# A change to a kernel

A Trainium2 kernel in raw Bass. Each change is traced through the code before it is run; then its result is given, and at the end why.

## The inputs

The reference program's inputs, by name, type and shape:

~~~text
L0_attn_x: float32 [4, 512, 256]
L0_attn_wq_codes: float32 [256, 2048]
L0_attn_wq_scales: float32 [8, 2048]
L0_attn_bq: float32 [2048]
L0_attn_wk_codes: float32 [256, 2048]
L0_attn_wk_scales: float32 [8, 2048]
L0_attn_bk: float32 [2048]
L0_attn_wv_codes: float32 [256, 2048]
L0_attn_wv_scales: float32 [8, 2048]
L0_attn_bv: float32 [2048]
L0_attn_wo_codes: float32 [2048, 256]
L0_attn_wo_scales: float32 [64, 256]
L0_attn_bo: float32 [256]
L0_ffn_router_w: float32 [64, 256]
L0_ffn_router_bias: float32 [64]
L0_ffn_gate_w: float32 [64, 64, 256]
L0_ffn_up_w: float32 [64, 64, 256]
L0_ffn_down_w: float32 [64, 256, 64]
L0_ffn_sh_gate_w: float32 [2, 256, 256]
L0_ffn_sh_up_w: float32 [2, 256, 256]
L0_ffn_sh_down_w: float32 [2, 256, 256]
~~~

## The kernel

This version passes the check below. Parts that the changes do not touch are left out, as marked.

~~~python
from contextlib import ExitStack
import numpy as np
import concourse.bass as bass
from concourse import mybir
F32 = mybir.dt.float32
F32R = mybir.dt.float32r
I32 = mybir.dt.int32
BF16 = mybir.dt.bfloat16
F16 = mybir.dt.float16
ACT = mybir.ActivationFunctionType
ALU = mybir.AluOpType
X = mybir.AxisListType.X
P = 128
D = 256
DC = D // P
# ... lines 16 to 19 left out
F = 64
CAP = 32
# ... lines 22 to 26 left out
EG = 4
NG = E // EG
# ... lines 29 to 66 left out
    def at(self, offset, name, shape, dt=F32):
        size = int(np.prod(shape[1:])) * (2 if dt in (BF16, F16) else 4)
        assert offset + size <= self.end, (name, offset, size, self.end)
        return self.nc.alloc_sbuf_tensor_at(name, shape, dt, offset=self.base + offset)
# ... lines 71 to 83 left out
def macaron_layer(nc, a, out):
    rows = nc.dram_tensor("rows", (N, ROW), F32).ap()
    zrows = [nc.dram_tensor(f"zrows{n}", (K * N + NG * P, D), F32).ap() for n in range(2)]
    with ExitStack() as ctx:
# ... lines 88 to 90 left out
        for k in range(2):
            xT.append(m.keep(f"xT{k}", [P, DC, N], F32R))
            xh.append(nc.alloc_sbuf_tensor_at(f"xh{k}", [P, DC, 2 * N], F16, offset=nc.sbuf_base - 4 * DC * N))
        ident, twice = m.keep("ident", [P, P]), m.keep("twice", [P, P])
        down_t = m.keep("down_t", [P, N // 2])
        rank_w = m.keep("rank_w", [P, P], BF16)
        selj = m.keep("selj", [E, EG, NG])
# ... lines 98 to 105 left out
        rw = m.keep("rw", [P, DC, 2 * E], F32R)
        pick = m.keep("pick", [P, E])
        gw = [m.keep(f"gw{k}", [P, DC, SH], F32R) for k in range(2)]
        uw = [m.keep(f"uw{k}", [P, DC, SH], F32R) for k in range(2)]
# ... lines 110 to 119 left out
        first = m.keep("first", [P, CAP])
        cand = m.keep("cand", [E, 2 * CAP])
        top = m.keep("top", [E, CAP])
# ... lines 123 to 140 left out
        A, Bm, C0, Dm, Em, Fm, SIZE = 0, 16384, 47104, 71680, 97344, 113728, 121920
# ... lines 142 to 154 left out
        z = [m.at(Bm + 4096 * s, f"z{s}", [P, 4 * D]) for s in range(ZS)]
        z_place = [Bm + 4096 * s for s in range(7)] + [Em + 4096 * s for s in range(3)] + [Fm, Fm + 4096] \
            + [A + 4096 * s for s in range(4)]
        zl = [m.at(o, f"zl{i}", [P, 4 * D]) for i, o in enumerate(z_place)]
        oT = [[m.at(Bm + 16384 + 4096 * s + 2048 * k, f"oT{k}_{s}", [P, S], F16) for k in range(2)] for s in range(2)]
        axn = m.at(Bm + 24576, "axn", [P, 4, D])
        sil = [m.at(C0 + 2048 * k, f"sil{k}", [P, CH]) for k in range(2)]
        hid = [m.at(C0 + 4096 + 2048 * k, f"hid{k}", [P, CH]) for k in range(2)]
        hT = [m.at(C0 + 8192 + 8192 * k, f"hT{k}", [P, SM, CH], F32R) for k in range(2)]
        h = [m.at(C0 + 2048 * s, f"h{s}", [P, 2, S], F16) for s in range(4)]
        pT = [m.at(C0 + 8192 + 8192 * s, f"pT{s}", [P, 2 * 4, S], F16) for s in range(2)]
        pr = [m.at(Em + 2048 * s, f"pr{s}", [P, S]) for s in range(4)]
        v = [[m.at(Em + 8192 + 4096 * s + 2048 * k, f"v{k}_{s}", [P, 4, 2 * HD], F16) for k in range(2)] for s in range(2)]
        keys = m.at(Dm + 4096, "keys", [P, N // 2])
        maskT = m.at(Dm + 10240, "maskT", [P, N // 2], BF16)
        shares = [m.at(Dm + 512 * t, f"shares{t}", [P, P]) for t in range(4)]
# ... lines 171 to 178 stand in the diff
        qT = [[m.at(Dm + 4096 * s + 2048 * k, f"qT{k}_{s}", [P, S], F16) for k in range(2)] for s in range(2)]
        kT = [[m.at(Dm + 8192 + 4096 * s + 2048 * k, f"kT{k}_{s}", [P, S], F16) for k in range(2)] for s in range(2)]
        vs = [m.at(Dm + 16384 + 2048 * s, f"vs{s}", [P, 2, 2 * HD]) for s in range(2)]
        junk = [m.at(Dm + 20480 + 1024 * s, f"junk{s}", [P, S], BF16) for s in range(2)]
        xn = [m.at((Fm, Fm + 4096, Em, Em + 4096)[s], f"xn{s}", [P, 4, D]) for s in range(4)]
        raw_cs = m.at(Fm, "raw_cs", [P, 2, 4, D])
        raw_g = m.at(C0 + 8192, "raw_g", [P, DC, SH])
        raw_u = m.at(C0 + 12288, "raw_u", [P, DC, SH])
        raw_d = m.at(C0 + 16384, "raw_d", [P, SM, D])
        raw_r = m.at(Dm + 8192, "raw_r", [P, DC, E])
        rank_f = m.at(Dm, "rank_f", [P, P])
        gate0, gate1, up0, up1, tb0, tb1, rl0, rl1 = m.banks(("gate0", "gate1", "up0", "up1", "tb0", "tb1", "rl0", "rl1"))
# ... lines 191 to 202 stand in the diff
        q = dict(zip(names.split(), sems))
        def several(name, count):
            group = [nc.alloc_semaphore(name=f"{name}{s}") for s in range(count)]
            sems.extend(group)
            return group
        x_in, rows_out, raw_in, xg_in = several("x_in", 4), several("rows_out", 4), several("raw_in", RAWS[0]), several("xg_in", XGS)
        z_out, z_in, zl_in, zeroed, bv_in = several("z_out", YS), several("z_in", ZS), several("zl_in", NT), several("zeroed", 2), several("bv_in", 2)
        p_turned = [several(f"p_turned{s}_", 4) for s in range(2)]
        @ctx.callback
        def _():
            nc.clear_and_free_semaphores(sems)
            nc.all_engine_barrier()
        block = ctx.enter_context(nc.Block())
        CONSTS, PACE, QK_AT = 12, 5, 9
        shared = ((raw_r, [rw[:, :, k * E:(k + 1) * E] for k in range(2)], "in_r"), (raw_g, [t[:] for t in gw], "in_g"),
                  (raw_u, [t[:] for t in uw], "in_u"), (raw_d, [t[:] for t in dw], "in_d"))
# ... lines 219 to 237 left out
        def gate_up_of(G, k, e):
            part = raw_at(G)[:, k * 2 * EG * F:(k + 1) * 2 * EG * F]
            return part.rearrange("p (w e f) -> p w e f", w=2, e=EG)[:, :, e, :]
        def down_of(G, e):
            return raw_at(G)[e % 2 * F:(e % 2 + 1) * F, 4 * D + e // 2 * D:4 * D + (e // 2 + 1) * D]
# ... lines 243 to 247 left out
        def _(pe):
# ... lines 249 to 262 left out
            def warm_y(lap, n):
                pe.wait_ge(q["y_sb"], NG * (lap + 1))
                keep_warm(rl1, n)
            def turn(C):
# ... lines 267 to 269 left out
                elif C == 4:
                    pe.wait_ge(q["y_sb"], NG)
# ... lines 272 to 281 left out
                for h in range(2):
                    if 0 < C < 4:
                        pe.wait_ge(q["lo_done"], 2 * (C - 1) + h + 1)
                    for t in range(2):
                        for d in range(DC):
                            ins = pe.transpose(turn_bank(C)[h][:, d * 2 * P + t * P:d * 2 * P + (t + 1) * P],
                                               xn_of(C)[:, 2 * h + t, d * P:(d + 1) * P], ident[:])
                    ins.then_inc(q["xt_turned"], 1)
            def router(C):
# ... lines 291 to 296 left out
                for d in range(DC):
                    for k, u in enumerate(xT):
                        ins = pe.matmul(rl[c % 2][:], rw[:, d, :], u[:, d, (C % NCH) * CH:(C % NCH + 1) * CH],
                                        start=(d == 0 and k == 0), stop=(d == DC - 1 and k == 1))
                ins.then_inc(q["lgT_done"], 1)
            def logits(C):
                c = chunk_of(C)
                pe.wait_ge(q["lgT_sb"], c + 1)
                pe.wait_ge(q["pick_ready"], 1)
                for t in range(4):
                    ins = pe.matmul(rl[c % 2][:, t * E:(t + 1) * E], lgT[:, t * P:(t + 1) * P], pick[:], start=True, stop=True)
                ins.then_inc(q["lg_done"], 1)
            def gate_up(n):
                lap, ch, mi = n // 16, n // SM % NCH, n % SM
                if n == 0:
                    pe.wait_ge(q["p_lo"], 3)
                elif n == 16:
                    pe.wait_ge(q["exp_done"], 4 * U)
                elif n == 17:
                    pe.wait_ge(q["v_sum"], U)
                if n % SM == 0:
# ... lines 318 to 324 stand in the diff
                    for d in range(DC):
                        ins = mm3(pe, bank[bank_of(n)][:], [u[:, d, mi * P:(mi + 1) * P] for u in wt],
                                  [u[:, d, ch * CH:(ch + 1) * CH] for u in xT], d == 0, d == DC - 1)
                ins.then_inc(q["gu_done"], 1)
            def expert_sums(c):
                pe.wait_ge(q["sum_ready"], 3)
                for t in range(4):
                    pe.wait_ge(zl_in[4 * (c - NCH) + t], 32)
                    for k in range(K):
                        pe.matmul(tb[t // 2][:, (t % 2) * D:(t % 2 + 1) * D], shares[t][:], zl[4 * (c - NCH) + t][:, k * D:(k + 1) * D],
                                  start=False, stop=False)
            def down(c):
                lap, final = c // NCH, c == 2 * NCH - 1
                if not final:
                    pe.wait_ge(q["hlo_done"], SM * (c + 1))
                if c == 0:
# ... lines 341 to 357 left out
            def turn_mask(lap):
                pe.wait_ge(q["mask_ready"], NCH * (lap + 1))
                pe.wait_ge(q["sh_done"], NCH * (lap + 1))
                for i in range(NT // 2):
                    ins = pe.transpose(rl[i // 4][:, (i % 4) * P:(i % 4 + 1) * P],
                                       mask[:, 2 * i:2 * i + 2, :].rearrange("p a e -> p (a e)"), ident[:])
# ... lines 364 to 371 left out
            def candidates(lap):
                pe.wait_ge(q["first_done"], lap + 1)
                for b in range(2):
                    ins = pe.matmul(rl0[0:E, b * CAP:(b + 1) * CAP], ident[:, b * E:(b + 1) * E], first[:],
                                    start=True, stop=True)
                ins.then_inc(q["cand_done"], 1)
            def table(lap):
                pe.wait_ge(q["top_done"], lap + 1)
                for j in range(EG):
                    ins = pe.matmul(rl1[j * CAP:(j + 1) * CAP, 0:NG], top[:], selj[:, j, :], start=True, stop=True)
                ins.then_inc(q["tab_done"], 1)
            def turn_expert(G):
                pe.wait_ge(xg_in[G % XGS], 16 * (G // XGS + 1))
                if G % NG == 0:
                    pe.wait_ge(q["hid_ready"], 16 * (G // NG) + AMID[0])
                pe.wait_ge(q["sb_x"], G)
                for k in range(DC):
                    ins = pe.transpose(b_x[:, k * P:(k + 1) * P], xg[G % XGS][:, k * P:(k + 1) * P], ident[:])
                ins.then_inc(q["turned"], 1)
            def expert_in(G):
                s = G % 2
                pe.wait_ge(*raw_landed(G))
# ... lines 394 to 420 stand in the diff
                b0, h = 2 * batch_of(u) * S, u % 2
                for d in range(DC):
                    ins = mm3(pe, bank[:], [t[:, 2 * n + d, h * HD:(h + 1) * HD] for t in w[pair_of(u) % 2]],
                              [t[:, d, b0:b0 + S] for t in xh], d == 0, d == DC - 1)
                return ins
            def queries(u):
                if u % (2 * B) == 0:
                    pe.wait_ge(q["aw_ready"], 4 * pair_of(u) + 1)
                if u < 2 * B:
                    pe.wait_ge(q["lo_done"], 2 * (4 + batch_of(u)) + 2)
                if u > 0:
                    pe.wait_ge(q["q_lo"], u)
                project(b_p0, 0, u).then_inc(q["q_done"], 1)
            def keys_of(u):
                if u % (2 * B) == 0:
                    pe.wait_ge(q["aw_ready"], 4 * pair_of(u) + 2)
# ... lines 437 to 441 left out
            def norm_qk(p):
                pe.wait_ge(q["qk_squared"], p + 1)
                if p == 0:
                    pe.wait_ge(q["ehid_done"], QK_AT)
# ... lines 446 to 451 left out
            def norm(p):
                pe.wait_ge(q["squared"], p + 1)
                if p == 0:
                    pe.wait_ge(q["ehid_done"], NG)
# ... lines 456 to 460 left out
            def values(n):
# ... lines 462 to 473 left out
                for t in range(2):
                    t0 = 2 * batch_of(n) * S + (2 * (n % 2) + t) * P
                    for d in range(DC):
                        ins = mm3(pe, b_v[:, t * D:(t + 1) * D], [u[:, d, t0:t0 + P] for u in xh],
                                  [u[:, 4 + d, :] for u in w[pair_of(n) % 2]], d == 0, d == DC - 1)
# ... lines 479 to 538 left out
            gate_up(2)
            logits(3)
            gate_up(3)
            turn_mask(0)
            rank(0)
            gate_up(4)
            gate_up(5)
            down(0)
            candidates(0)
            gate_up(6)
            table(0)
            gate_up(7)
            gate_up(8)
            turn_expert(0)
            turn_expert(1)
            expert_in(0)
# ... lines 555 to 621 stand in the diff
            gate_up(12)
            norm(0)
            warm_down(2, 6)
            gate_up(13)
            down(2)
            warm_y(0, 8)
            gate_up(14)
            turn(4)
            gate_up(15)
            keys_of(0)
            queries(0)
            values(0)
            queries(1)
            keys_of(1)
            scores(0, 0)
            scores(0, 1)
# ... lines 638 to 875 left out
            gate_up(20)
            turn(11)
            warm_out(9)
            router(11)
            logits(11)
            gate_up(21)
            turn_mask(1)
            rank(1)
            gate_up(22)
            down(4)
            gate_up(23)
            candidates(1)
            keep_warm(rl1, 9)
            table(1)
            gate_up(24)
            warm_down(5, 4)
# ... lines 892 to 961 stand in the diff
            down(6)
            gate_up(29)
            warm_y(1, 5)
            gate_up(30)
            gate_up(31)
            down(7)
        @block.scalar
        def _(act):
            def job(j):
                src, (hi, lo), sem = shared[j]
                act.wait_ge(q[sem], 16)
                act.activation(hi, src[:], ACT.Copy).then_inc(q["p_hi"], 1)
            def zero_out(piece):
                n = K * N // ZPIECES[0]
                act.wait_ge(q["chain"], 1)
                act.dma_start(zrows[0][piece * n:(piece + 1) * n, :].rearrange("(p a r) d -> p a (r d)", p=P, r=4),
                              zero[:].unsqueeze(1).broadcast_to([P, n // P // 4, 4 * D])).then_inc(zeroed[0], 16)
# ... lines 979 to 990 left out
            def high(C):
                for h in range(2):
                    qd = 2 * (C % 4) + h
                    act.wait_ge(q["xt_turned"], 2 * C + h + 1)
                    if 4 <= C < 8:
                        act.activation(halves_of(C, h)[0], turn_bank(C)[h][:].rearrange("p (c t) -> p c t", c=DC), ACT.Copy,
                                       scale=2.0).then_inc(q["hi_done"], 1)
                        continue
                    act.activation(xT[0][:, :, qd * 2 * P:(qd + 1) * 2 * P],
                                   turn_bank(C)[h][:].rearrange("p (c t) -> p c t", c=DC), ACT.Copy).then_inc(q["hi_done"], 1)
            def silu(n):
# ... lines 1002 to 1006 left out
                act.activation(sil[n % 2][:], gate[bank_of(n)][:], ACT.Silu).then_inc(q["sil_done"], 1)
            def hidden_high(n):
# ... lines 1009 to 1013 left out
                act.activation(hT[0][:, n % SM, :], hid[n % 2][:], ACT.Copy).then_inc(q["hhi_done"], 1)
            def logits_out(C):
# ... lines 1016 to 1020 left out
                    act.wait_ge(q["lg_done"], c)
                act.activation(lgT[:], rl[c % 2][:], ACT.Copy).then_inc(q["lgT_sb"], 1)
            def exp_weights(lap):
                act.wait_ge(q["sh_done"], NCH * (lap + 1))
                act.activation(ex[:], ex[:], ACT.Exp).then_inc(q["exp_done_w"], 1)
            def mask_out(lap):
                for b in range(2):
                    act.wait_ge(q["maskT_done"], 2 * lap + b + 1)
                    act.activation(maskT[:, b * 512:(b + 1) * 512], rl[b][:], ACT.Copy).then_inc(q["maskT_sb"], 1)
            def gathered(G):
                s = G % 2
                act.wait_ge(q["turned"], G + 1)
                if G >= 2:
                    act.wait_ge(q["act_done"], G - 1)
                act.activation(xgT[s][:], b_x.rearrange("p (k t) -> p k t", k=DC), ACT.Copy).then_inc(q["sb_x"], 1)
            def expert_silu(G):
# ... lines 1037 to 1048 stand in the diff
                if G >= YS:
                    act.wait_ge(z_out[G % YS], 16 * (G // YS))
                act.activation(y[G % YS][:], b_y, ACT.Copy, scale=ws[:, G % NG:G % NG + 1]).then_inc(q["y_sb"], 1)
            def queries(u):
                act.wait_ge(q["q_done"], u + 1)
                act.wait_ge(q["qk_ready"], pair_of(u) + 1)
                if u >= 2:
                    act.wait_ge(q["s_done"], 4 * (u - 1))
                act.activation(qT[u % 2][0][:], b_p0[:], ACT.Identity, bias=bqs[:, pair_of(u) % 2, u % 2:u % 2 + 1]
                               ).then_inc(q["q_hi"], 1)
            def keys_of(u):
                act.wait_ge(q["k_done"], u + 1)
                act.wait_ge(q["qk_ready"], pair_of(u) + 1)
                if u >= 2:
                    act.wait_ge(q["s_done"], 4 * (u - 1))
                act.activation(kT[u % 2][0][:], b_p1[:], ACT.Identity, bias=bks[:, pair_of(u) % 2, u % 2:u % 2 + 1]
                               ).then_inc(q["k_hi"], 1)
            def values(n):
                g, half = n // 2, n % 2
# ... lines 1068 to 1070 left out
                act.activation(v[g % 2][0][:, 2 * half:2 * half + 2, :].rearrange("p t f -> p (t f)"),
                               vs[half][:].rearrange("p t f -> p (t f)"), ACT.Copy).then_inc(q["v_hi"], 1)
# ... lines 1073 to 1082 left out
            def probs_high(u, i):
# ... lines 1084 to 1089 left out
                act.activation(h[n % 4][:, 0, :], pr[n % 4][:], ACT.Copy).then_inc(q["p_high"], 1)
            def outputs(u):
# ... lines 1092 to 1094 left out
                act.activation(oT[u % 2][0][:], b_o[:], ACT.Copy, scale=2.0 ** -OBITS).then_inc(q["o_hi"], 1)
# ... lines 1096 to 1146 left out
            silu(3)
            mask_out(0)
            hidden_high(2)
            hidden_high(3)
            zero_out(2)
            zero_out(3)
            exp_weights(0)
            silu(4)
            silu(5)
            hidden_high(4)
            hidden_high(5)
            silu(6)
            silu(7)
            gathered(0)
            gathered(1)
            expert_silu(0)
# ... lines 1163 to 1169 stand in the diff
            gathered(4)
            expert_out(0)
# ... lines 1172 to 1200 stand in the diff
            gathered(11)
            expert_silu(10)
# ... lines 1203 to 1233 stand in the diff
            squares(0)
            silu(12)
            hidden_high(11)
            silu(13)
            normalise(4)
            hidden_high(12)
            hidden_high(13)
            high(4)
            silu(14)
            squares_qk(1)
            silu(15)
            hidden_high(14)
            hidden_high(15)
            keys_of(0)
            queries(0)
            queries(1)
# ... lines 1250 to 1476 left out
            normalise(11)
            hidden_high(18)
            high(11)
            silu(19)
            silu(20)
            logits_out(11)
            exp_weights(1)
            mask_out(1)
            silu(21)
            hidden_high(19)
            hidden_high(20)
            silu(22)
            silu(23)
            hidden_high(21)
            hidden_high(22)
            hidden_high(23)
# ... lines 1493 to 1519 stand in the diff
            gathered(24)
# ... lines 1521 to 1564 stand in the diff
            silu(28)
            silu(29)
            hidden_high(28)
            hidden_high(29)
            silu(30)
            silu(31)
            hidden_high(30)
            hidden_high(31)
        @block.vector
        def _(dve):
            own = Chain(dve, q["chain"])
            def low_job(j):
                src, (hi, lo), sem = shared[j]
                dve.wait_ge(q["p_hi"], j + 1)
                dve.tensor_tensor(lo, src[:], f32(hi), ALU.subtract).then_inc(q["p_lo"], 1)
            def statistics(C):
# ... lines 1581 to 1583 left out
                elif C < 8:
                    dve.wait_ge(q["x_added"], 2 * (C - 4) + 2)
                    if C < 6:
                        dve.wait_ge(q["x_done"], 4 * (C - 4) + 4)
                    else:
                        dve.wait_ge(q["xp_done"], 4 * (C - 6) + 4)
# ... lines 1590 to 1599 left out
            def shift(C):
# ... lines 1601 to 1604 left out
                dve.scalar_tensor_tensor(out=nmr[:, t], in0=mv[:, t, 0], scalar=-1.0, in1=rstd[:, t], op0=ALU.mult,
                                         op1=ALU.mult).then_inc(q["nmr_ready"], 1)
            def low(C):
                for h in range(2):
                    qd = 2 * (C % 4) + h
                    dve.wait_ge(q["hi_done"], 2 * C + h + 1)
                    if 4 <= C < 8:
                        hi, lo = halves_of(C, h)
                        dve.scalar_tensor_tensor(out=lo, in0=turn_bank(C)[h][:].rearrange("p (c t) -> p c t", c=DC), scalar=2.0,
                                                 in1=hi, op0=ALU.mult, op1=ALU.subtract).then_inc(q["lo_done"], 1)
                        continue
                    hi, lo = (t[:, :, qd * 2 * P:(qd + 1) * 2 * P] for t in xT)
                    dve.tensor_tensor(lo, turn_bank(C)[h][:].rearrange("p (c t) -> p c t", c=DC), f32(hi), ALU.subtract
                                      ).then_inc(q["lo_done"], 1)
            def picks():
                dve.wait_ge(q["consts"], 2)
                dve.tensor_tensor(pick[:], ident[:, 0:E], ident[:, E:2 * E], ALU.add).then_inc(q["pick_ready"], 1)
# ... lines 1622 to 1626 left out
            def route(C):
# ... lines 1628 to 1633 left out
                own.did(dve.tensor_tensor(lgb[s][:, :, 0:E], lg, rbias[:].unsqueeze(1).broadcast_to([P, 4, E]), ALU.add))
                own.did(dve.tensor_reduce(mx[:, t], lg, X, ALU.max))
                own.wait()
                dve.tensor_tensor(ex[:, t, :], lg, mx[:, t].unsqueeze(2).broadcast_to([P, 4, E]), ALU.subtract
# ... lines 1638 to 1648 left out
            def hidden(n):
# ... lines 1650 to 1654 left out
                dve.tensor_tensor(hid[n % 2][:], up[bank_of(n)][:], sil[n % 2][:], ALU.mult).then_inc(q["hid_ready"], 1)
# ... lines 1656 to 1662 left out
            def range_weights(j):
                dve.wait_ge(q["qk_ready"], 1)
                codes = raw_of(j)[0]
                dve.tensor_scalar(codes, codes, qk_scale[:, j:j + 1].bitcast(F32), 1.0, ALU.mult, ALU.mult
# ... lines 1667 to 1675 left out
            def add_shared(c):
                if c == 2 * NCH - 1:
                    dve.wait_ge(q["x_done"], NT + 4)
                for o in range(2):
# ... lines 1680 to 1682 left out
                    dve.scalar_tensor_tensor(out=xs, in0=tb[o][:], scalar=0.5, in1=xs, op0=ALU.mult, op1=ALU.add
                                             ).then_inc(q["x_added"], 1)
            def sum_weights(lap):
                dve.wait_ge(q["w_ready"], lap + 1)
                if lap > 0:
                    dve.wait_ge(q["xp_done"], 8)
# ... lines 1689 to 1691 left out
            def spread_shares():
                dve.wait_ge(q["consts"], CONSTS + 3)
                dve.wait_ge(q["sum_ready"], 2)
                dve.wait_ge(q["turned"], 2 * NG)
                for t in range(4):
                    ins = dve.tensor_scalar(shares[t][:], twice[:], share[:, NT - 4 + t:NT - 3 + t], None, ALU.mult)
# ... lines 1698 to 1705 left out
            def first_keys(n):
                best8 = first[:, 8 * n:8 * n + 8]
                ins = dve.max(best8, keys[:])
                if n == CAP // 8 - 1:
# ... lines 1710 to 1715 left out
            def top_keys(lap):
                dve.wait_ge(q["cand_done"], lap + 1)
                own.did(dve.tensor_copy(cand[:], rl0[0:E, 0:2 * CAP]))
                own.wait()
                for n in range(CAP // 8):
                    best8 = top[:, 8 * n:8 * n + 8]
                    ins = dve.max(best8, cand[:])
                    if n == CAP // 8 - 1:
# ... lines 1724 to 1729 left out
            def indices(lap):
                dve.wait_ge(q["tab_done"], lap + 1)
                own.did(dve.tensor_scalar(slot_f[:], rl1[:, 0:NG], -1.0, RANK + 4.0 * N + 3.0, ALU.mult, ALU.add))
                own.wait()
                own.did(dve.tensor_tensor(slot_i[:], slot_f[:], dump[:], ALU.min))
                own.did(dve.tensor_scalar(slot_t[:], slot_f[:], float(K * N - 1), None, ALU.min))
                own.wait()
                dve.tensor_single_scalar(tok_i[:], slot_t[:], 2, ALU.arith_shift_right).then_inc(q["idx_ready"], 1)
            def slot_weights(G):
                s, g = G % 2, G % NG
                dve.wait_ge(xg_in[G % XGS], 16 * (G // XGS + 1))
                if G >= 2:
                    dve.wait_ge(q["ws_ready"], G - 1)
                own.did(dve.tensor_tensor(wtmp[s][:], xg[G % XGS][:, D:ROW], sel[:, 60 - EG * g:60 - EG * g + E], ALU.mult))
                own.wait()
                dve.tensor_reduce(ws[:, g:g + 1], wtmp[s][:], X, ALU.add).then_inc(q["ws_ready"], 1)
            def expert_hidden(G):
# ... lines 1747 to 1755 stand in the diff
                if lap == 0:
                    dve.wait_ge(z_in[I % ZS], 16 * (I // ZS + 1))
                else:
                    dve.wait_ge(zl_in[i], 32)
                own.did(dve.tensor_tensor(zi[:, 0:2 * D], zi[:, 0:2 * D], zi[:, 2 * D:4 * D], ALU.add))
                own.wait()
                own.did(dve.tensor_tensor(zi[:, 0:D], zi[:, 0:D], zi[:, D:2 * D], ALU.add))
                own.wait()
                dve.wait_ge(q["x_added"], 2 * (NCH * lap + i // 4 + 1))
                dve.wait_ge(q["sum_ready"], lap + 1)
                dve.scalar_tensor_tensor(out=x[:, i, :], in0=zi[:, 0:D], scalar=share[:, i:i + 1], in1=x[:, i, :], op0=ALU.mult,
                                         op1=ALU.add).then_inc(q["x_done"], 1)
            def queries(u):
                dve.wait_ge(q["q_hi"], u + 1)
                dve.wait_ge(q["qk_ready"], pair_of(u) + 1)
                dve.scalar_tensor_tensor(out=qT[u % 2][1][:], in0=b_p0[:], scalar=bqs[:, pair_of(u) % 2, u % 2:u % 2 + 1],
# ... lines 1772 to 1777 left out
            def scales_qk(p):
# ... lines 1779 to 1784 left out
                own.did(dve.tensor_scalar(qk_scale[:], qk_halves[:], -float(2 ** ZBITS), 203.0 * 2 ** ZBITS, ALU.mult, ALU.add))
                own.did(dve.tensor_scalar(qk_undo[:], qk_halves[:], float(2 ** ZBITS), 50.0 * 2 ** ZBITS, ALU.mult, ALU.add))
                own.wait()
                own.did(dve.scalar_tensor_tensor(out=kappa[:, s:s + 1], in0=qk_undo[:, 0:1].bitcast(F32), scalar=SCALE,
                                                 in1=qk_undo[:, 1:2].bitcast(F32), op0=ALU.mult, op1=ALU.mult))
                for scaled, b, k in ((bqs, bq, 0), (bks, bk, 1)):
                    own.did(dve.scalar_tensor_tensor(out=scaled[:, s, :], in0=b[:, 2 * p:2 * p + 2], scalar=2.0,
                                                     in1=qk_scale[:, k:k + 1].bitcast(F32).broadcast_to([P, 2]),
                                                     op0=ALU.mult, op1=ALU.mult))
                own.wait()
                dve.tensor_scalar(minus_kappa[:, s:s + 1], kappa[:, s:s + 1], -1.0, None, ALU.mult).then_inc(q["qk_ready"], 1)
            def scales(p):
# ... lines 1797 to 1802 left out
                own.did(dve.tensor_scalar(vo_scale[:, s, :], halves[:], -float(2 ** ZBITS), 202.0 * 2 ** ZBITS, ALU.mult, ALU.add))
                own.did(dve.tensor_scalar(vo_undo[:, s, :], halves[:], float(2 ** ZBITS), 51.0 * 2 ** ZBITS, ALU.mult, ALU.add))
                own.wait()
                own.did(dve.scalar_tensor_tensor(out=o_undo[:, s:s + 1], in0=vo_undo[:, s, 0:1].bitcast(F32), scalar=2.0 ** (OBITS + 1),
                                                 in1=vo_undo[:, s, 1:2].bitcast(F32), op0=ALU.mult, op1=ALU.mult))
                dve.tensor_scalar(bvb[s][:], bvb[s][:], vo_scale[:, s, 0:1].bitcast(F32), 2.0, ALU.mult, ALU.mult
                                  ).then_inc(q["scale_ready"], 1)
            def values(n):
# ... lines 1811 to 1815 left out
                dve.tensor_tensor(vs[n % 2][:], b_v[:].rearrange("p (t f) -> p t f", t=2),
                                  bvb[s][:].unsqueeze(1).broadcast_to([P, 2, 2 * HD]), ALU.add).then_inc(q["v_sum"], 1)
            def maxima(u, i):
# ... lines 1819 to 1826 left out
                dve.tensor_scalar(nmax[:, u % 2, i:i + 1], peaks[:, n % 2:n % 2 + 1], minus_kappa[:, s:s + 1],
                                  PBITS * float(np.log(2.0)), ALU.mult, ALU.add).then_inc(q["nmax_ready"], 1)
            def sums(u):
# ... lines 1830 to 1837 left out
                dve.tensor_tensor(rinv[:, u % 4, :], rsum_o[:], o_undo[:, s:s + 1].broadcast_to([P, 4]), ALU.mult).then_inc(q["rinv_ready"], 1)
            def outputs(u):
                dve.wait_ge(q["o_hi"], u + 1)
                dve.scalar_tensor_tensor(out=oT[u % 2][1][:], in0=b_o[:], scalar=2.0 ** -OBITS, in1=oT[u % 2][0][:],
                                         op0=ALU.mult, op1=ALU.subtract).then_inc(q["o_lo"], 1)
            def add(u, o):
# ... lines 1844 to 1848 left out
                for t in range(2):
                    i = 2 * o + t
                    xs = x[:, batch_of(u) * 4 + i, :]
                    ins = dve.scalar_tensor_tensor(out=xs, in0=b_out[:, t * D:(t + 1) * D],
                                                   scalar=rinv[:, u % 4, i:i + 1], in1=xs, op0=ALU.mult, op1=ALU.add)
                ins.then_inc(q["ax_added"], 1)
            def fills():
# ... lines 1856 to 1860 left out
                for e in range(EG):
                    own.did(dve.memset(sel[e * CAP:(e + 1) * CAP, 60 + e:61 + e], 0.5))
# ... lines 1863 to 2265 left out
        def _(pool):
# ... lines 2267 to 2288 left out
            def masked(lap):
                pool.wait_ge(q["exp_done_w"], lap + 1)
                pool.wait_ge(q["mask_ready"], NCH * (lap + 1))
                pool.tensor_tensor(ex[:], ex[:], mask[:], ALU.mult).then_inc(q["w_ready"], 1)
            def gather(G):
# ... lines 2294 to 2299 left out
                if g >= PACE:
                    pool.wait_ge(q["turned"], G - PACE + 1)
                if G >= XGS:
                    if g < PACE:
                        pool.wait_ge(q["turned"], G - XGS + 1)
                    pool.wait_ge(q["ws_ready"], G - XGS + 1)
# ... lines 2306 to 2308 left out
            def scatter(G):
# ... lines 2310 to 2312 left out
                pool.wait_ge(q["y_sb"], G + 1)
                pool.indirect_dma_start(out=zrows[lap], out_offset=bass.IndirectOffsetOnAxis(ap=slot_i[:, g:g + 1], axis=0),
                                        in_=y[G % YS][:], in_offset=None).then_inc(z_out[G % YS], 16)
            def combine(I):
                zi = z[I % ZS]
                pool.wait_ge(z_in[I % ZS], 16 * (I // ZS + 1))
                pool.tensor_tensor(zi[:, 0:2 * D], zi[:, 0:2 * D], zi[:, 2 * D:4 * D], ALU.add).then_inc(q["zp_chain"], 1)
                pool.wait_ge(q["zp_chain"], 3 * (I - 8) + 1)
                pool.tensor_tensor(zi[:, 0:D], zi[:, 0:D], zi[:, D:2 * D], ALU.add).then_inc(q["zp_chain"], 1)
                pool.wait_ge(q["zp_chain"], 3 * (I - 8) + 2)
                pool.wait_ge(q["x_added"], 2 * (I // 4 + 1))
                pool.wait_ge(q["sum_ready"], 1)
                pool.tensor_scalar(zi[:, 0:D], zi[:, 0:D], share[:, I:I + 1], 1.0, ALU.mult, ALU.mult).then_inc(q["zp_chain"], 1)
                pool.wait_ge(q["zp_chain"], 3 * (I - 8) + 3)
                pool.tensor_tensor(x[:, I, :], x[:, I, :], zi[:, 0:D], ALU.add).then_inc(q["xp_done"], 1)
            def scale_weights(p, j):
                codes, scales = raw_of(j)
                pool.wait_ge(q["aw_in"], 16 * (2 * p + j // 2 + 1))
                pool.tensor_tensor(codes, codes, scales, ALU.mult).then_inc(q["w_mul"], 1)
            def range_weights(p, j):
# ... lines 2333 to 2339 left out
                pool.tensor_scalar(codes, codes, scale, 1.0, ALU.mult, ALU.mult).then_inc(q["w_scaled"], 1)
# ... lines 2341 to 2344 left out
            def high_weights(p, j):
# ... lines 2346 to 2349 left out
                elif p == 1:
                    pool.wait_ge(q["x_done"], 8)
                    pool.wait_ge(q["xp_done"], 8)
# ... lines 2353 to 2359 left out
            def add_bias(b):
                pool.wait_ge(q["in_bo"], 16)
                pool.wait_ge(q["ax_added"], 2 * (2 * B * BIASED + 2 * b + 2))
                pool.tensor_tensor(x[:, 4 * b:4 * b + 4, :], x[:, 4 * b:4 * b + 4, :], bo[:].unsqueeze(1).broadcast_to([P, 4, D]),
# ... lines 2364 to 2368 left out
            def values(n):
                g, half = n // 2, n % 2
                pool.wait_ge(q["v_hi"], n + 1)
                hi, lo = (t[:, 2 * half:2 * half + 2, :].rearrange("p t f -> p (t f)") for t in v[g % 2])
                pool.tensor_tensor(lo, vs[half][:].rearrange("p t f -> p (t f)"), hi, ALU.subtract).then_inc(q["v_lo"], 1)
# ... lines 2374 to 2396 left out
            def identity():
                then(pool.memset(ident[:], 0.0))
                then(pool.affine_select(out=ident[:], in_=ident[:], compare_op=ALU.not_equal, fill=1.0,
# ... lines 2400 to 2411 left out
            def selectors():
                then(pool.iota(dump[:], [[P, NG]], base=K * N, channel_multiplier=1, allow_small_or_imprecise_dtypes=True))
                then(pool.memset(selj[:], 0.0))
                then(pool.affine_select(out=selj[:], in_=selj[:], compare_op=ALU.not_equal, fill=1.0, base=0,
                                        pattern=[[-1, EG], [-EG, NG]], channel_multiplier=1))
# ... lines 2417 to 2660 left out
        def _(sp):
            def load(G):
                if G == NG:
                    sp.wait_ge(q["out_done"], 2 * U)
                if G % NG >= RAWS[G // NG]:
                    sp.wait_ge(q["y_done"], G - RAWS[G // NG] + 1)
# ... lines 2667 to 2705 left out
            def load_z(I):
                lap, i = I // NT, I % NT
                if i == 0:
                    sp.wait_ge(q["y_done"], NG * (lap + 1))
                    for s in range(YS):
                        sp.wait_ge(z_out[s], 16 * len(range(s, NG * (lap + 1), YS)))
                if ZS <= I < 8 + ZS:
                    sp.wait_ge(q["x_done"], I - ZS + 1)
                elif 8 + ZS <= I < NT:
                    sp.wait_ge(q["xp_done"], I - ZS - 7)
# ... lines 2716 to 2753 left out
            def store_x(i):
                if i < 12:
                    sp.wait_ge(q["x_done"], 8 + i + 1)
# ... lines 2757 to 2759 left out
                sp.dma_start(out.rearrange("b (i p) d -> (b i) p d", p=P)[i, :, :], x[:, i, :]).then_inc(q["stored"], 16)
# ... lines 2761 to 2944 left out
            sp.wait_ge(q["stored"], 16 * NT)
NAMES = ("x wq_codes wq_scales wk_codes wk_scales wv_codes wv_scales wo_codes wo_scales bq bk bv bo".split(),
         "router_w router_bias gate_w up_w down_w sh_gate_w sh_up_w sh_down_w".split())
def laid_out(t):
    def lines(w):
        return w.reshape(-1, P, w.shape[-1]).transpose(1, 0, 2)
    def pairs(which):
        cols = [lines(t[w + which]).reshape(P, DC, PAIRS, 2 * HD).transpose(2, 0, 1, 3) for w in ("wq", "wk", "wv")]
        rows = t["wo" + which].reshape(PAIRS, 2, P, D).transpose(0, 2, 1, 3)
        return np.stack([np.concatenate([cols[0], cols[1]], 2), np.concatenate([cols[2], rows], 2)], 1)
    def grouped(w):
        return w.transpose(0, 2, 1).reshape(NG, EG, DC, P, F).transpose(0, 3, 2, 1, 4)
# ... lines 2957 to 2959 left out
    down = t["down_w"].reshape(NG, EG // 2, 2, D, F).transpose(0, 2, 4, 1, 3).reshape(NG, P, EG * P)
# ... lines 2961 to 2984 left out
~~~

## The check

Each version is built for the chip and then run in the instruction-level simulator with its race detector on. The run must end, and the outputs must be finite and agree with the reference within bounds. A version can fail by a data race, a semaphore race, a deadlock, NaN or inf, wrong values, a read of memory that it has not written, or a refusal by the build. The simulator fills memory that was never written with NaN and refuses most reads of bytes that still belong to an earlier tile. The race detector takes semaphore waits and drains, with what follows from them, as order. Queue order serves between TensorE's matmuls and transposes, except in the row-tile case below; on another engine it does not order a compute instruction's write after an earlier compute instruction's read, whatever the distance. It also counts as data races, when nothing orders them, two engines on one PSUM bank and 32-partition quadrant, reads included; two matmuls from different row tiles of one tiling mode into one bank and quadrant; and two Pool instructions in which different Q7 cores both read or both write the same 16 partitions, the cores being counted from each operand's start partition. A wait on an engine's compute instruction covers its earlier compute instructions. Most reads of SBUF or PSUM bytes last written under another tensor's name are refused, padding included.

## Change 1, to the kernel above

~~~diff
--- before.py
+++ after.py
@@ -171,8 +171,7 @@
         xg = [m.at(Dm + 12288 + 1280 * s if s < 4 else Dm + 1280 * (s - 4), f"xg{s}", [P, ROW]) for s in range(XGS)]
         xgT = [m.at(Dm + 17408 + 1024 * s, f"xgT{s}", [P, DC, P]) for s in range(2)]
         esil = [m.at(Dm + 19456 + 256 * s, f"esil{s}", [P, F]) for s in range(2)]
-        ehid = [m.at(Dm + 19968 + 512 * s, f"ehid{s}", [P, 2, F]) for s in range(2)]
-        ehT = [m.at(Dm + 20992 + 512 * s, f"ehT{s}", [P, P]) for s in range(2)]
+        ehT = [m.at(Dm + 20992 + 256 * s, f"ehT{s}", [P, F]) for s in range(2)]
         wtmp = [m.at(Dm + 22016 + 256 * s, f"wtmp{s}", [P, E]) for s in range(2)]
         ws = m.at(Dm + 22528, "ws", [P, NG])
         y = [m.at(Dm + 22592 + 1024 * s if s < 3 else Dm + 8192 + 1024 * (s - 3), f"y{s}", [P, D]) for s in range(YS)]
@@ -191,12 +190,12 @@
         b_s0, b_s1, b_s2, b_v, b_o, b_out, b_p0, b_p1 = m.banks(("b_s0", "b_s1", "b_s2", "b_v", "b_o", "b_out", "b_p0",
                                                                  "b_p1"))
         gate, up, tb, rl, b_s, b_p = ((gate0, gate1), (up0, up1), (tb0, tb1), (rl0, rl1), (b_s0, b_s1, b_s2), (b_p0, b_p1))
-        b_x, b_h, b_act, b_y = gate1[:, 0:D], up1[:, 0:P], rl0[:, 0:P], rl1[:, 0:D]
+        b_x, b_act, b_y = gate1[:, 0:D], (rl0[:, 0:P], up1[:, 0:P]), rl1[:, 0:D]
         ctx.enter_context(nc.psum_tensor("all_banks", [P, 8 * 512], F32))
         names = ("consts p_hi p_lo veps_ready rstd_ready nmr_ready xn_ready xt_turned hi_done lo_done "
                  "lgT_done lgT_sb pick_ready lg_done sh_done exp_done_w sum_ready w_ready w_out mask_ready maskT_done maskT_sb kidx_done keys_done "
                  "first_done cand_done top_done tab_done idx_ready gu_done sil_done hid_ready hhi_done hlo_done down_done x_added "
-                 "turned sb_x act_done esil_done ehid_done h_turned sb_h y_done y_sb ws_ready x_done xp_done zp_chain stored "
+                 "turned sb_x act_done esil_done ehid_done y_done y_sb ws_ready x_done xp_done zp_chain stored "
                  "chain aw_in w_mul w_hi aw_ready bo_added s_done nmax_ready exp_done rinv_ready p_split p_high pv_done q_done "
                  "q_hi q_lo k_done k_hi k_lo v_done v_sum v_hi v_lo o_hi o_lo out_done ax_added qk_squared qk_normed qk_ready w_scaled peak_ready squared normed scale_ready in_r in_g in_u in_d in_b in_rb in_bo")
         sems = [nc.alloc_semaphore(name=n) for n in names.split()]
@@ -318,7 +317,7 @@
                     pe.wait_ge(q["lo_done"], 2 * (ch + 8 * lap) + 2)
                 if n % 16 == AMID[-1] + 1:
                     pe.wait_ge(q["sb_x"], NG * (lap + 1))
-                    pe.wait_ge(q["sb_h"], NG * (lap + 1))
+                    pe.wait_ge(q["ehid_done"], NG * (lap + 1))
                 if n >= 2:
                     pe.wait_ge(q["hid_ready"], piece_ahead(n) + 1)
                 for bank, wt in ((gate, gw), (up, uw)):
@@ -394,27 +393,27 @@
                 pe.wait_ge(q["sb_x"], G + 1)
                 if G % NG == 0:
                     pe.wait_ge(q["idx_ready"], G // NG + 1)
-                if G > 0:
-                    pe.wait_ge(q["ehid_done"], G)
-                if G == QK_AT:
+                if G > 1:
+                    pe.wait_ge(q["ehid_done"], G - 1)
+                if G >= QK_AT and G % 2 == 0:
                     pe.wait_ge(q["qk_ready"], 1)
-                for k in range(DC):
-                    for e in range(EG):
-                        ins = pe.matmul(b_act[e * CAP:(e + 1) * CAP, :], xgT[s][:, k, e * CAP:(e + 1) * CAP],
-                                        gate_up_of(G, k, e), start=(k == 0), stop=(k == DC - 1))
+                for wt in range(2):
+                    for pair in range(EG // 2):
+                        for k in range(DC):
+                            for half in range(2):
+                                e = 2 * pair + half
+                                ins = pe.matmul(b_act[s][half * F:(half + 1) * F, F * wt + CAP * pair:F * wt + CAP * (pair + 1)],
+                                                gate_up_of(G, k, e)[:, wt, :], xgT[s][:, k, e * CAP:(e + 1) * CAP],
+                                                start=(k == 0), stop=(k == DC - 1))
                 ins.then_inc(q["act_done"], 1)
-            def expert_hidden(G):
-                pe.wait_ge(q["ehid_done"], G + 1)
-                pe.wait_ge(q["sb_h"], G)
-                pe.transpose(b_h, ehid[G % 2][:].rearrange("p h f -> p (h f)"), ident[:]).then_inc(q["h_turned"], 1)
             def expert_out(G):
                 s = G % 2
-                pe.wait_ge(q["sb_h"], G + 1)
+                pe.wait_ge(q["ehid_done"], G + 1)
                 if G % NG == 0:
                     pe.wait_ge(q["idx_ready"], G // NG + 1)
                 pe.wait_ge(q["y_sb"], G)
                 for e in range(EG):
-                    ins = pe.matmul(b_y[e * CAP:(e + 1) * CAP, :], ehT[s][e % 2 * F:(e % 2 + 1) * F, e * CAP:(e + 1) * CAP],
+                    ins = pe.matmul(b_y[e * CAP:(e + 1) * CAP, :], ehT[s][e % 2 * F:(e % 2 + 1) * F, e // 2 * CAP:(e // 2 + 1) * CAP],
                                     down_of(G, e), start=True, stop=True)
                 ins.then_inc(q["y_done"], 1)
             def project(bank, n, u):
@@ -555,67 +554,51 @@
             turn_expert(2)
             expert_in(1)
             turn_expert(3)
-            expert_hidden(0)
             expert_in(2)
             expert_out(0)
             turn_expert(4)
             expert_in(3)
-            expert_hidden(1)
             turn_expert(5)
             expert_in(4)
             turn_expert(6)
-            expert_hidden(2)
             expert_out(1)
             gate_up(9)
             expert_in(5)
-            expert_hidden(3)
             expert_out(2)
-            expert_hidden(4)
             turn_expert(7)
             expert_in(6)
             expert_out(3)
-            expert_hidden(5)
             turn_expert(8)
             expert_in(7)
             expert_out(4)
             turn_expert(9)
             expert_in(8)
             expert_out(5)
-            expert_hidden(6)
             turn_expert(10)
-            expert_hidden(7)
             norm_qk(0)
             down(1)
-            expert_hidden(8)
             expert_out(6)
             expert_in(9)
             turn_expert(11)
             expert_out(7)
             expert_in(10)
-            expert_hidden(9)
             turn_expert(12)
             expert_in(11)
             expert_out(8)
             expert_in(12)
             turn_expert(13)
-            expert_hidden(10)
             expert_out(9)
             expert_in(13)
             turn_expert(14)
             expert_out(10)
             turn_expert(15)
-            expert_hidden(11)
             gate_up(10)
-            expert_hidden(12)
-            expert_hidden(13)
             expert_out(11)
             expert_in(14)
             expert_out(12)
-            expert_hidden(14)
             expert_out(13)
             expert_in(15)
             expert_out(14)
-            expert_hidden(15)
             expert_out(15)
             gate_up(11)
             warm_down(2, 5)
@@ -892,70 +875,54 @@
             turn_expert(16)
             expert_in(16)
             turn_expert(17)
-            expert_hidden(16)
             turn_expert(18)
             expert_in(17)
             expert_out(16)
             turn_expert(19)
             expert_in(18)
-            expert_hidden(17)
             turn_expert(20)
-            expert_hidden(18)
             expert_in(19)
             expert_out(17)
-            expert_hidden(19)
             turn_expert(21)
             expert_in(20)
             expert_out(18)
             turn_expert(22)
             expert_in(21)
             expert_out(19)
-            expert_hidden(20)
             turn_expert(23)
             down(5)
-            expert_hidden(21)
             expert_in(22)
             expert_out(20)
             turn_expert(24)
             expert_in(23)
             expert_out(21)
-            expert_hidden(22)
             turn_expert(25)
             gate_up(25)
-            expert_hidden(23)
             expert_out(22)
             expert_in(24)
             turn_expert(26)
             expert_out(23)
             expert_in(25)
-            expert_hidden(24)
             turn_expert(27)
             expert_out(24)
             expert_in(26)
-            expert_hidden(25)
             gate_up(26)
-            expert_hidden(26)
             turn_expert(28)
             expert_in(27)
             expert_out(25)
             turn_expert(29)
-            expert_hidden(27)
             expert_in(28)
             expert_out(26)
             turn_expert(30)
-            expert_hidden(28)
             expert_in(29)
             expert_out(27)
             expert_in(30)
             expert_out(28)
-            expert_hidden(29)
             gate_up(27)
-            expert_hidden(30)
             turn_expert(31)
             expert_out(29)
             expert_in(31)
             expert_out(30)
-            expert_hidden(31)
             expert_out(31)
             warm_y(1, 1)
             gate_up(28)
@@ -1037,12 +1004,7 @@
                 act.wait_ge(q["act_done"], G + 1)
                 if G >= 2:
                     act.wait_ge(q["ehid_done"], G - 1)
-                act.activation(esil[G % 2][:], b_act[:, 0:F], ACT.Silu).then_inc(q["esil_done"], 1)
-            def expert_hidden(G):
-                act.wait_ge(q["h_turned"], G + 1)
-                if G >= 2:
-                    act.wait_ge(q["y_done"], G - 1)
-                act.activation(ehT[G % 2][:], b_h, ACT.Copy).then_inc(q["sb_h"], 1)
+                act.activation(esil[G % 2][:], b_act[G % 2][:, 0:F], ACT.Silu).then_inc(q["esil_done"], 1)
             def expert_out(G):
                 act.wait_ge(q["y_done"], G + 1)
                 act.wait_ge(q["ws_ready"], G + 1)
@@ -1163,7 +1125,6 @@
             gathered(2)
             hidden_high(6)
             expert_silu(1)
-            expert_hidden(0)
             expert_silu(2)
             gathered(3)
             silu(8)
@@ -1172,29 +1133,21 @@
             hidden_high(7)
             expert_silu(3)
             gathered(5)
-            expert_hidden(1)
             squares_qk(0)
             gathered(6)
             expert_silu(4)
-            expert_hidden(2)
             expert_out(1)
-            expert_hidden(3)
             expert_silu(5)
             expert_out(2)
-            expert_hidden(4)
             gathered(7)
             expert_silu(6)
             expert_out(3)
             expert_silu(7)
             gathered(8)
             expert_out(4)
-            expert_hidden(5)
             gathered(9)
             expert_silu(8)
-            expert_hidden(6)
             expert_out(5)
-            expert_hidden(7)
-            expert_hidden(8)
             gathered(10)
             expert_out(6)
             expert_silu(9)
@@ -1203,31 +1156,24 @@
             expert_out(7)
             expert_silu(11)
             gathered(12)
-            expert_hidden(9)
             silu(9)
             expert_out(8)
             expert_silu(12)
             gathered(13)
             expert_out(9)
-            expert_hidden(10)
             expert_silu(13)
             gathered(14)
             hidden_high(8)
-            expert_hidden(11)
             gathered(15)
             hidden_high(9)
             expert_out(10)
-            expert_hidden(12)
             expert_out(11)
             expert_silu(14)
             silu(10)
-            expert_hidden(13)
             expert_out(12)
             expert_out(13)
             expert_silu(15)
-            expert_hidden(14)
             expert_out(14)
-            expert_hidden(15)
             hidden_high(10)
             expert_out(15)
             silu(11)
@@ -1493,27 +1439,21 @@
             gathered(16)
             expert_silu(16)
             gathered(17)
-            expert_hidden(16)
             gathered(18)
             expert_silu(17)
             gathered(19)
             expert_silu(18)
-            expert_hidden(17)
-            expert_hidden(18)
             expert_out(16)
             expert_silu(19)
             gathered(20)
             expert_out(17)
             gathered(21)
-            expert_hidden(19)
             expert_silu(20)
             expert_out(18)
             gathered(22)
-            expert_hidden(20)
             expert_out(19)
             expert_silu(21)
             silu(24)
-            expert_hidden(21)
             gathered(23)
             expert_silu(22)
             expert_out(20)
@@ -1521,44 +1461,34 @@
             gathered(25)
             expert_out(21)
             expert_silu(23)
-            expert_hidden(22)
             silu(25)
-            expert_hidden(23)
             expert_out(22)
             expert_silu(24)
             gathered(26)
             expert_out(23)
             expert_silu(25)
-            expert_hidden(24)
             expert_out(24)
-            expert_hidden(25)
             expert_silu(26)
             hidden_high(24)
             hidden_high(25)
             gathered(27)
-            expert_hidden(26)
             gathered(28)
             expert_silu(27)
             silu(26)
             expert_out(25)
             gathered(29)
             expert_silu(28)
-            expert_hidden(27)
             expert_out(26)
-            expert_hidden(28)
             gathered(30)
             expert_silu(29)
             expert_out(27)
             expert_out(28)
-            expert_hidden(29)
             expert_silu(30)
             hidden_high(26)
             gathered(31)
-            expert_hidden(30)
             expert_out(29)
             expert_silu(31)
             expert_out(30)
-            expert_hidden(31)
             silu(27)
             expert_out(31)
             hidden_high(27)
@@ -1747,9 +1677,8 @@
                 s = G % 2
                 dve.wait_ge(q["esil_done"], G + 1)
                 if G >= 2:
-                    dve.wait_ge(q["h_turned"], G - 1)
-                dve.tensor_tensor(ehid[s][:], b_act[:, F:2 * F].unsqueeze(1).broadcast_to([P, 2, F]),
-                                  esil[s][:].unsqueeze(1).broadcast_to([P, 2, F]), ALU.mult).then_inc(q["ehid_done"], 1)
+                    dve.wait_ge(q["y_done"], G - 1)
+                dve.tensor_tensor(ehT[s][:], b_act[s][:, F:2 * F], esil[s][:], ALU.mult).then_inc(q["ehid_done"], 1)
             def combine(I):
                 lap, i = I // NT, I % NT
                 zi = (z[I % ZS], zl[i])[lap]
~~~

### Trace

1. The diff, hunk by hunk.
- Tiles: `ehid` is dropped; `ehT` becomes two [P, F] tiles at Dm+20992 and Dm+21248.
- Banks: `b_h` is dropped; `b_act` becomes a pair, `rl0[:, 0:P]` for even G and `up1[:, 0:P]` for odd G. Semaphores `h_turned` and `sb_h` disappear.
- `gate_up`: the wait at n % 16 == AMID[-1]+1 moves from `sb_h` to `ehid_done` >= NG*(lap+1).
- PE `expert_in`: the wait becomes `ehid_done` >= G-1 for G > 1. The `qk_ready` wait applies to even G from QK_AT on. Weights become stationary, with output columns F*wt + CAP*pair.
- PE `expert_hidden` is removed; `expert_out` waits on `ehid_done` >= G+1 and reads new `ehT` columns.
- The PE and ACT schedules lose every `expert_hidden` call; ACT `expert_silu` reads `b_act[G % 2]`.
- DVE `expert_hidden` waits on `y_done` >= G-1 in place of `h_turned` >= G-1, and writes `ehT[s]`.

2. Shapes of the new matmul. `gate_up_of(G, k, e)[:, wt, :]` is [128, 64] and stationary; `xgT[s][:, k, e*32:(e+1)*32]` is [128, 32] and moving. The output is 64 partitions by 32 columns. For e = 3 (pair 1, half 1) and wt = 1 the target is partitions 64..127, columns 96..127, inside the 128 columns of `b_act`. Gate values occupy columns 0..63 and up values 64..127, so `b_act[s][:, 0:F]` and `b_act[s][:, F:2 * F]` are the right two operands. The shapes agree.

3. Do the interleaved `start` flags destroy a partial sum? The order is wt, pair, k, half. Half 0 fills quadrants 0 and 1, half 1 quadrants 2 and 3. The Trainium skill's PSUM page says that the first matmul of a group clears only the written-bits of the bank in the quadrants it writes, leaving data alone. The next `start` in a half's quadrants comes after k = 1 of the previous group there, so no group is open when bits are cleared.

4. `expert_out` takes `ehT[s][e % 2 * F:..., e // 2 * CAP:...]`, a [64, 32] stationary operand. For e = 3 that is partitions 64..127, columns 32..63, exactly where step 2 put expert 3. `down_of(G, 3)` starts at partition 64 as well. The contraction over F is correct.

5. Legality of the DVE product: `b_act[s][:, F:2 * F]` is the only PSUM input and `esil[s]` is in SBUF, so the one-PSUM-input rule holds. The two `ehT` tiles end at Dm+21504, below `wtmp` at Dm+22016. The sizes are harmless.

6. Is `up1` free when `expert_in(1)` writes it? `turn_expert(0)` already waits for `hid_ready` at AMID[0], and `up1` was formerly taken by the transposes in the same window. The values of AMID and `bank_of` are left out. At the far end, `gate_up` waits for `ehid_done` >= NG*(lap+1), which covers the DVE read of the last odd bank, and ACT's read through `esil_done`. Nothing printed contradicts the reuse.

7. Reuse of `b_act[s]`: `expert_in(G)` waits for `ehid_done` >= G-1, the hidden of G-2, the previous user of that bank. Reuse of `ehT[s]`: DVE waits for `y_done` >= G-1, so `expert_out(G-2)` has read it. Both counts are exact as hazard protection.

8. The new `y_done` wait makes DVE depend on PE's `expert_out`, so PE's issue order must be run by hand. Does each PE wait on `ehid_done` come after the `expert_out` it now implies?
- `expert_in(4)` needs `ehid_done` 3, hence hidden(2), hence `y_done` 1; `expert_out(0)` is earlier.
- `expert_in(5)` needs 4, hence hidden(3), hence `y_done` 2; `expert_out(1)` is earlier.
- `expert_in(6)` needs 5, hence hidden(4), hence `y_done` 3; `expert_out(2)` is earlier.
- `expert_in(8)` needs 7, hence hidden(6), hence `y_done` 5; `expert_out(4)` is earlier.
- `expert_out(5)` needs 6, hence hidden(5), hence `y_done` 4; satisfied.

9. Next on PE come `turn_expert(10)`, `norm_qk(0)`, `down(1)`, `expert_out(6)`. `norm_qk(0)` executes `pe.wait_ge(q["ehid_done"], QK_AT)`, with QK_AT = 9 from `CONSTS, PACE, QK_AT = 12, 5, 9`. The ninth increment is DVE's `expert_hidden(8)`. That call now executes `dve.wait_ge(q["y_done"], G - 1)`, which is `y_done` >= 7.

10. How many `y_done` increments precede `norm_qk(0)`? PE has issued `expert_out(0)` to `expert_out(5)`, six in all. The seventh is `expert_out(6)`, behind `norm_qk(0)` and `down(1)` on the same queue. PE waits for DVE's ninth hidden, and DVE waits for PE's seventh output.

11. Could the left-out DVE schedule avoid this? Nine increments of `ehid_done` require nine calls with distinct G, at least one with G >= 8, so at least one waits for `y_done` >= 7. No order of calls escapes. The printed code has no other increment of either semaphore. Formerly hidden(8) needed only `h_turned` 7, from PE `expert_hidden(6)`, which stood before `norm_qk(0)`.

12. The `qk_ready` change: the first even G at or above 9 is 10, and `expert_in(10)` comes after `norm_qk(0)`. The odd `expert_in(9)` goes to `up1`. The bank of `norm_qk` is left out, but the earlier `expert_hidden(8)` wrote `up1` right after it without `qk_ready`, which suggests that it is not `up1`. This point is not reached in any case.

13. Weighing: the layout, accumulation and buffer protection hold in the printed lines. The cycle PE `norm_qk(0)` -> `ehid_done` 9 -> DVE `expert_hidden(8)` -> `y_done` 7 -> PE `expert_out(6)` is closed on every schedule. No race was found ahead of it. The forecast is a deadlock in the first lap.

Verdict before the run: it deadlocks (chance of passing: 3 in 100).

### Result

The version deadlocked.

~~~text
DeadlockException: Deadlock detected!
simulate(): machine quiescent with 17 timeline(s) still parked — deadlock:
  core 0 I-11077: parked on SemWait { wait: SyncWait { sync_type: semaphore, id: 141, ant_name: Some("y_done"), wait_mode: sem_ge_imm, wait_value: Some(7), wait_reg: None }, receive_overhead_ns: 7 }
  core 0 I-15053: parked on SemWait { wait: SyncWait { sync_type: semaphore, id: 142, ant_name: Some("y_sb"), wait_mode: sem_ge_imm, wait_value: Some(7), wait_reg: None }, receive_overhead_ns: 8 }
  core 0 I-16379: parked on SemWait { wait: SyncWait { sync_type: semaphore, id: 141, ant_name: Some("y_done"), wait_mode: sem_ge_imm, wait_value: Some(7), wait_reg: None }, receive_overhead_ns: 0 }
  core 0 I-7711: parked on SemWait { wait: SyncWait { sync_type: semaphore, id: 141, ant_name: Some("y_done"), wait_mode: sem_ge_imm, wait_value: Some(7), wait_reg: None }, receive_overhead_ns: 4 }
[cut]
~~~

## Trying a fix

Steps 9 to 11 found this fault: with `QK_AT` at 9, `norm_qk(0)` needs `expert_hidden(8)`, whose new wait is the reported `y_done` 7; two other parked waits carry that number too, another shows `y_sb` 7, and the list is cut. A repair needs deeper `ehT` buffering.

~~~diff
--- before.py
+++ after.py
@@ -172,5 +172,5 @@
         xgT = [m.at(Dm + 17408 + 1024 * s, f"xgT{s}", [P, DC, P]) for s in range(2)]
         esil = [m.at(Dm + 19456 + 256 * s, f"esil{s}", [P, F]) for s in range(2)]
-        ehT = [m.at(Dm + 20992 + 256 * s, f"ehT{s}", [P, F]) for s in range(2)]
+        ehT = [m.at(Dm + 19968 + 256 * s, f"ehT{s}", [P, F]) for s in range(6)]
         wtmp = [m.at(Dm + 22016 + 256 * s, f"wtmp{s}", [P, E]) for s in range(2)]
         ws = m.at(Dm + 22528, "ws", [P, NG])
@@ -408,5 +408,4 @@
                 ins.then_inc(q["act_done"], 1)
             def expert_out(G):
-                s = G % 2
                 pe.wait_ge(q["ehid_done"], G + 1)
                 if G % NG == 0:
@@ -414,5 +413,6 @@
                 pe.wait_ge(q["y_sb"], G)
                 for e in range(EG):
-                    ins = pe.matmul(b_y[e * CAP:(e + 1) * CAP, :], ehT[s][e % 2 * F:(e % 2 + 1) * F, e // 2 * CAP:(e // 2 + 1) * CAP],
+                    ins = pe.matmul(b_y[e * CAP:(e + 1) * CAP, :],
+                                    ehT[G % len(ehT)][e % 2 * F:(e % 2 + 1) * F, e // 2 * CAP:(e // 2 + 1) * CAP],
                                     down_of(G, e), start=True, stop=True)
                 ins.then_inc(q["y_done"], 1)
@@ -1677,7 +1677,7 @@
                 s = G % 2
                 dve.wait_ge(q["esil_done"], G + 1)
-                if G >= 2:
-                    dve.wait_ge(q["y_done"], G - 1)
-                dve.tensor_tensor(ehT[s][:], b_act[s][:, F:2 * F], esil[s][:], ALU.mult).then_inc(q["ehid_done"], 1)
+                if G >= len(ehT):
+                    dve.wait_ge(q["y_done"], G - len(ehT) + 1)
+                dve.tensor_tensor(ehT[G % len(ehT)][:], b_act[s][:, F:2 * F], esil[s][:], ALU.mult).then_inc(q["ehid_done"], 1)
             def combine(I):
                 lap, i = I // NT, I % NT
~~~

With six tiles `expert_hidden(8)` needs only `y_done` 3, issued before `norm_qk(0)`. The old `h_turned` chain already implied `expert_out(G - 5)`; the new wait asks for `expert_out(G - 6)`, so it adds no cycle. The tiles end at Dm+21504, inside bytes formerly held by `ehid` and `ehT`. The main risks are a hidden race where `junk` or `vs` shares those bytes, or in ordering once supplied by the dropped semaphores; passing is likely. Chance of passing: 83 in 100.

The patched version passed the check.

The run confirms that six `ehT` slots cure the deadlock with the change's dataflow intact; the patched version was not run on a chip. No order beyond protecting the slots is added, and no overlap is given up; in each partition, 1024 of the 1536 bytes freed by the change are taken back. "A repair needs deeper `ehT` buffering" is too strong: issuing `expert_out(6)` before `norm_qk(0)` would also break this cycle, though that was not run.

## Why change 1 failed

The deciding rule is queue order: a wait on an engine's queue holds that queue's later work. The Trainium skill's architecture page gives each engine its own instruction stream, joined to the others only by semaphores.

In the passing kernel `h_turned` 7 guarded `ehid`; it came from PE `expert_hidden(6)`, before `norm_qk(0)`. ACT's own `y_done` wait guarded `ehT`. A chip would hang too, since these are waits that nothing can satisfy.

The trace in hindsight. Steps 9 to 11 decided it. Step 11 holds for any DVE order, so the left-out DVE schedule does not matter.

Step 12 is false in "the earlier `expert_hidden(8)` wrote `up1` right after it": `down(1)` stood between `norm_qk(0)` and `expert_hidden(8)`. Its inference about the bank of `norm_qk` remained a guess from left-out lines.

Step 6 rested on the left-out AMID and `bank_of`. The patched version keeps that `up1` reuse and the new matmul order of step 3, which supports both in the simulator.

To carry over. When removing an intermediate step lengthens a buffer's life to the final consumer, replay the consumer engine's whole queue with the new semaphore counts. Include unrelated calls such as `norm_qk(0)` that wait for a run-ahead deeper than the remaining buffers allow.
